# A change to a kernel

A Trainium2 kernel in raw Bass. Each change is traced through the code before it is run; then its result is given, and at the end why.

## The inputs

From the reference program:

~~~python
kernel_name = 'mk_flamingo_gated_d2_seqx_r8_1d5e99'
~~~

The reference program's inputs, by name, type and shape:

~~~text
x: float32 [64, 64, 128]
ctx_1024: float32 [64, 64, 128]
mask_BxS2_bk0: bool [64, 64]
g_xattn: float32 [2]
g_ffn: float32 [2]
L0_xattn_ln_x_g: float32 [128]
L0_xattn_ln_x_b: float32 [128]
L0_xattn_ln_l_g: float32 [128]
L0_xattn_ln_l_b: float32 [128]
L0_xattn_q_gamma: float32 [64]
L0_xattn_k_gamma: float32 [64]
L0_xattn_W_q: float32 [128, 128]
L0_xattn_W_kv: float32 [128, 256]
L0_xattn_W_out: float32 [128, 128]
L0_xattn_b_out: float32 [128]
L0_ffn_norm_g: float32 [128]
L0_ffn_norm_b: float32 [128]
L0_ffn_slot_g: float32 [128]
L0_ffn_slot_b: float32 [128]
L0_ffn_scale: float32 [1]
L0_ffn_slot_embeds: float32 [16, 64, 128]
L0_ffn_Wg: float32 [16, 128, 256]
L0_ffn_bg: float32 [16, 256]
L0_ffn_Wu: float32 [16, 128, 256]
L0_ffn_bu: float32 [16, 256]
L0_ffn_Wd: float32 [16, 256, 128]
L0_ffn_bd: float32 [16, 128]
L1_xattn_gamma_media: float32 [128]
L1_xattn_beta_media: float32 [128]
L1_xattn_gamma_lat: float32 [128]
L1_xattn_beta_lat: float32 [128]
L1_xattn_Wq: float32 [128, 1024]
L1_xattn_bq: float32 [1024]
L1_xattn_Wkv: float32 [128, 2048]
L1_xattn_bkv: float32 [2048]
L1_xattn_Wo: float32 [1024, 128]
L1_xattn_bo: float32 [128]
L1_ffn_router_w: float32 [8, 128]
L1_ffn_w_gate: float32 [8, 256, 128]
L1_ffn_w_up: float32 [8, 256, 128]
L1_ffn_w_down: float32 [8, 128, 256]
~~~

## The kernel

This version passes the check below. Parts that the changes do not touch are left out, as marked.

~~~python
from contextlib import ExitStack
import concourse.bass as bass
from concourse import mybir
F32 = mybir.dt.float32
F32R = mybir.dt.float32r
U8 = mybir.dt.uint8
U32 = mybir.dt.uint32
ALU = mybir.AluOpType
ACT = mybir.ActivationFunctionType
AX = mybir.AxisListType
P = 128
BATCHES = 64
SEQ = 64
D = 128
PAIRS = BATCHES // 2
OB = 8
OP = OB // 2
OT = OB * SEQ
OCTETS = BATCHES // OB
# ... lines 20 to 22 left out
def need(eng, sem, count):
    if isinstance(count, int) and count <= 0:
        return
    eng.wait_ge(sem, count)
# ... lines 27 to 34 left out
def has_core(o):
    return not (isinstance(o, int) and o < 0)
def has_head(o):
    return not (isinstance(o, int) and o >= OCTETS - 1)
def column(vector):
    return vector.rearrange("(d a) -> d a", a=1)
def all_rows(vector):
    return vector.partition_broadcast(P)
def over(ap, n, at):
    ap = ap.unsqueeze(at)
# ... lines 45 to 50 stand in the diff
        sb = self.sb(keep)
        self.x = sb("x", [P, PAIRS, D])
        self.bn = sb("x_bn", [P, PAIRS, 6])
        self.stats = sb("x_stats", [P, PAIRS, 2])
        self.inv = sb("x_inv", [P, PAIRS])
        self.cstats = sb("ctx_stats", [P, PAIRS, 2])
        self.cinv = sb("ctx_inv", [P, PAIRS])
        self.ident = sb("ident", [P, P])
        self.gates = sb("gates", [P, 4])
        self.stored = keep.enter_context(nc.semaphore("out_stored"))
    def sb(self, ctx):
        def make(name, shape, dt=F32):
            return ctx.enter_context(self.nc.sbuf_tensor(name, shape, dt))
        return make
    def bank(self, ctx, name, shape=None, banks=1):
        shape = shape or [P, 512 * banks]
        return ctx.enter_context(self.nc.psum_tensor(name, shape, F32))
# ... lines 68 to 77 left out
def product3(pe, out, stationary, moving, start=True, stop=True, **more):
    pe.matmul(out, stationary[0], moving[0], start=start, stop=False, **more)
    pe.matmul(out, stationary[0], moving[1], start=False, stop=False, **more)
    return pe.matmul(out, stationary[1], moving[0], start=False, stop=stop, **more)
def tokens(ap):
    return ap.rearrange("(p b) n d -> (b n) p d", b=2)
def stage_start(c):
    nc, ins = c.nc, c.ins
    with ExitStack() as ctx:
        sb, sem = c.sb(ctx), c.sem(ctx)
# ... lines 88 to 92 left out
        def _(sp):
# ... lines 94 to 96 left out
            for g in range(4):
                src = ins["g_ffn" if g % 2 else "g_xattn"][g // 2:g // 2 + 1]
                sp.dma_start(graw[:, g:g + 1], src.partition_broadcast(P)).then_inc(gate_loaded, 16)
        @block.gpsimd
        def _(pool):
            pool.memset(c.ident[:], 0.0).then_inc(zeroed, 1)
# ... lines 103 to 115 left out
def stage_attention0(c):
    nc, ins = c.nc, c.ins
    HEADS, DH = 2, 64
    with ExitStack() as ctx:
        sb, sem = c.sb(ctx), c.sem(ctx)
# ... lines 121 to 131 left out
        bias = sb("mask_bias", [P, BATCHES * SEQ], F32R)
        ones = sb("ones_row0", [P, P], F32R)
        xh, ch = sb("x_hat0", [P, OP, D]), sb("ctx_hat0", [P, OP, D])
# ... lines 135 to 148 left out
        fresh = sb("x_fresh0", [P, OP, D])
        bn = sb("bn_a", [P, OP, 6])
        X, K = c.bank(ctx, "psX", [P, OB, P], 2), c.bank(ctx, "psK", [P, OB // 2, 2 * D], 2)
        S, T = c.bank(ctx, "psS", [P, OB, P], 2), c.bank(ctx, "psT", [P, OB, P], 2)
# ... lines 153 to 156 left out
        s = {n: sem("a_" + n) for n in names.split()}
# ... lines 158 to 206 left out
        def _(dve):
# ... lines 208 to 221 left out
            def finish(o):
                need(dve, s["out_proj"], o + 1)
                need(dve, s["x_biased"], o + 1)
                xo = c.x[:, bass.ds(4 * o, OP), :]
                dve.scalar_tensor_tensor(fresh[:], T[:, 0:OP, :], c.gates[:, 0:1], xo, ALU.mult, ALU.add
                                         ).then_inc(s["x_new"], 1)
                keep_fresh(c, dve, o, fresh, bn, s["x_new"], s["bn"])
# ... lines 229 to 290 left out
        def _(act):
# ... lines 292 to 297 left out
            def body(o, par):
                h = o + 1
                if has_head(o):
# ... lines 301 to 303 left out
                    act.activation(kvin[:, :, SEQ:P], X[:, OP:OB, :].rearrange("p t (b n) -> p (t b) n", b=2),
                                   ACT.Identity, bias=cols[:, 3:4], scale=cols[:, 2:3]).then_inc(s["kv_in"], 1)
                    act.activation(lat[:], X[:, OP:OB, :], ACT.Identity, bias=cols[:, 3:4], scale=cols[:, 2:3]
                                   ).then_inc(s["kv_in"], 1)
                    act.activation(kvin[:, :, 0:SEQ], X[:, 0:OP, :].rearrange("p t (b n) -> p (t b) n", b=2),
                                   ACT.Identity, bias=cols[:, 1:2], scale=cols[:, 0:1]).then_inc(s["kv_in"], 1)
                if has_core(o):
                    for g in range(2):
                        r = half_of(g)
                        need(act, s["shifted"], 2 * o + g + 1)
                        act.activation(pr[:, r, :], pr[:, r, :], ACT.Exp).then_inc(s["exped"], 1)
                if has_head(o):
# ... lines 316 to 319 left out
                    act.copy(kv[1 - par][:, 0:OB // 2, :], K[:]).then_inc(s["kv_copied"], 1)
# ... lines 321 to 323 left out
                    act.copy(q[:], X[:, 0:OP, :]).then_inc(s["q_copied"], 1)
                if has_head(o):
                    need(act, s["kv_proj"], 2 * h + 2)
                    act.copy(kv[1 - par][:, OB // 2:OB, :], K[:]).then_inc(s["kv_copied"], 1)
                if has_core(o):
                    need(act, s["pt"], o + 1)
                    need(act, s["av"], o)
                    for g in range(2):
                        act.copy(pT[:, half_of(g), :], T[:, half_of(g), :]).then_inc(s["probsT"], 1)
# ... lines 333 to 337 left out
                if has_core(o):
# ... lines 339 to 341 left out
                    act.copy(oT[DH:P, :, :], S[DH:P, :, SEQ:P]).then_inc(s["oT_ready"], 1)
                if has_head(o):
                    need(act, s["kt"], h + 1)
                    need(act, s["sim"], 2 * (h - 1))
                    act.activation(kT[1 - par][:], X[:], ACT.Identity, scale=gam[:, 1:2]).then_inc(s["kT_ready"], 1)
# ... lines 347 to 356 left out
        def _(pe):
            pe.wait_ge(s["wq_loaded"], 48)
            def body(o, par):
                h = o + 1
                if has_head(o):
# ... lines 362 to 368 left out
                    last.then_inc(s["tx"], 1)
                if has_core(o):
                    need(pe, s["kT_ready"], o + 1)
                    need(pe, s["qT_ready"], o + 1)
                    if isinstance(o, int) and o == 0:
                        pe.wait_ge(s["ones_ready"], 3)
# ... lines 375 to 414 left out
                if has_head(o):
# ... lines 416 to 422 left out
                    for p in range(OP):
                        last = pe.transpose(K[:, p // 2, (p % 2) * D:(p % 2 + 1) * D], qn[:, p, :], c.ident[:])
                    last.then_inc(s["qt"], 1)
            walk(pe, body)
def stage_experts0(c):
    nc, ins = c.nc, c.ins
    E, F = 16, 2 * P
# ... lines 430 to 444 stand in the diff
        bcol = sb("b_cols", [P, 2, EH])
        ng, nb = sb("norm_g", [P, D]), sb("norm_b", [P, D])
# ... lines 447 to 461 stand in the diff
        eo = [sb(f"expert_out{i}", [P, OP, D]) for i in range(2)]
        fresh, bn = sb("x_fresh1", [P, OP, D]), sb("bn_b", [P, OP, 6])
        G = [c.bank(ctx, f"psG{i}") for i in range(2)]
        U = [c.bank(ctx, f"psU{i}") for i in range(2)]
        OUT, DN = c.bank(ctx, "psOut", [P, OP, D]), c.bank(ctx, "psDown", [P, OP, D])
# ... lines 467 to 477 stand in the diff
        work = gel[0][:, 0:2 * PAIRS].rearrange("p (a t) -> p a t", a=2)
        sbn = gel[1][:, 0:6 * CH].rearrange("p (t n) -> p t n", n=6)
        se_raw = hid[0][:].rearrange("p a (b d) -> p (a b) d", d=D)
        se_hat = hid[1][:].rearrange("p a (b d) -> p (a b) d", d=D)
# ... lines 482 to 487 stand in the diff
                         .rearrange("(c p) d -> p c d", p=P)).then_inc(s["slots_loaded"], 16)
            for n, name in enumerate(("slot_g", "slot_b")):
                sp.dma_start(slot_cols[:, n:n + 1], column(ins["L0_ffn_" + name])).then_inc(s["vecs_loaded"], 16)
            sp.dma_start(slot_cols[:, 2:3], all_rows(ins["L0_ffn_scale"])).then_inc(s["vecs_loaded"], 16)
            sp.dma_start(ng[:], all_rows(ins["L0_ffn_norm_g"])).then_inc(s["vecs_loaded"], 16)
            sp.dma_start(nb[:], all_rows(ins["L0_ffn_norm_b"])).then_inc(s["vecs_loaded"], 16)
            for n, name in enumerate(("bg", "bu")):
                sp.dma_start(b_rows[:, n, :], ins["L0_ffn_" + name].rearrange("e (h f) -> (e h) f", h=2)
                             ).then_inc(s["rows_loaded"], 16)
            sp.dma_start(wg_raw[:], ins["L0_ffn_Wg"].rearrange("e d f -> d e f")).then_inc(s["wg_loaded"], 16)
            sp.dma_start(wu_raw[:], ins["L0_ffn_Wu"].rearrange("e d f -> d e f")).then_inc(s["wu_loaded"], 16)
            sp.dma_start(wd[:], ins["L0_ffn_Wd"].rearrange("e (h f) o -> f e h o", h=2)).then_inc(s["wd_loaded"], 16)
            for e in range(2):
                sp.dma_start(bd[e * SEQ:(e + 1) * SEQ, :, :],
                             ins["L0_ffn_bd"].rearrange("(c e) d -> e c d", e=2)[e].partition_broadcast(SEQ)
# ... lines 503 to 514 stand in the diff
                        need(pool, s["tx"], o)
                        t = xn[1 - par]
# ... lines 517 to 524 stand in the diff
        @block.vector
        def _(dve):
            x_stats(c, dve, s["aggr"])
            dve.wait_ge(s["slots_loaded"], 16)
            for t in range(CH):
                dve.bn_stats(sbn[:, t, :], se_raw[:, t, :]).then_inc(s["slot_bn"], 1)
            for t in range(CH):
                dve.wait_ge(s["slot_bn"], t + 1)
                dve.bn_aggr(sst[:, t, :], sbn[:, t, :]).then_inc(s["slot_aggr"], 1)
            dve.wait_ge(s["slot_aggr"], CH)
            norm_scales(dve, work, [(c.stats, True), (sst, False)], s["inv_a"])
            dve.wait_ge(s["inv_b"], 2)
            dve.reciprocal(c.inv[:], work[:, 0, 0:PAIRS]).then_inc(s["inv_done"], 1)
            dve.reciprocal(sinv[:], work[:, 1, 0:CH]).then_inc(s["inv_done"], 1)
            dve.wait_ge(s["inv_done"], 2)
            for t in range(CH):
                dve.tensor_scalar(se_hat[:, t, :], se_raw[:, t, :], sst[:, t, 0:1], sinv[:, t:t + 1],
                                  ALU.subtract, ALU.mult).then_inc(s["slot_hat"], 1)
            dve.wait_ge(s["b_t"], 1)
            dve.tensor_copy(bcol[:], DN[:, 0, 0:2 * EH]).then_inc(s["b_ready"], 1)
# ... lines 545 to 553 stand in the diff
                q = 4 * k + 2 * e + half
                need(dve, s["up"], q + 1)
                need(dve, s["gelu"], q + 1)
                need(dve, s["down"], 2 * k)
                dve.scalar_tensor_tensor(hid[e][:, half, :], U[half][:], bcol[:, 1, 4 * ch + 2 * e + half:][:, 0:1],
                                         gel[half][:], ALU.add, ALU.mult).then_inc(s["hidden"], 1)
            def expert_out(k, g, ch):
                need(dve, s["down"], 2 * k + g + 1)
# ... lines 562 to 594 stand in the diff
                            t = 4 * (o + 1) + p
# ... lines 596 to 604 stand in the diff
                        need(dve, s["up"], 4 * k)
                        for b in range(2):
                            hi, lo = (sl[i][n][:].rearrange("p e (t b) n -> p e t b n", b=2)[:, :, :, b, :] for n in (0, 1))
# ... lines 608 to 643 stand in the diff
                act.wait_ge(s["inv_a"], n + 1)
                act.activation(work[:, n, 0:wide], work[:, n, 0:wide], ACT.Sqrt).then_inc(s["inv_b"], 1)
            act.wait_ge(s["slot_gb"], 1)
            act.wait_ge(s["slot_tx"], 1)
            act.activation(se_T, M[:].rearrange("p a n -> p (a n)"), ACT.Identity, bias=slot_gb[:, 1:2],
                           scale=slot_gb[:, 0:1]).then_inc(s["slot_T"], 1)
# ... lines 650 to 658 stand in the diff
                q = 4 * k + 2 * e + half
                need(act, s["gate"], q + 1)
# ... lines 661 to 685 stand in the diff
                        need(act, s["sl_lo"], k)
                        for b in range(2):
# ... lines 688 to 708 stand in the diff
            pe.wait_ge(s["rows_loaded"], 32)
            for n in range(2):
                last = pe.transpose(DN[:, 0, n * EH:(n + 1) * EH], b_rows[:, n, :], c.ident[0:EH, 0:EH])
            last.then_inc(s["b_t"], 1)
            pe.wait_ge(s["slot_hat"], CH)
            for t in range(CH):
                last = pe.transpose(M[:, t // OP, (t % OP) * P:(t % OP + 1) * P], se_hat[:, t, :], c.ident[:])
            last.then_inc(s["slot_tx"], 1)
            pe.wait_ge(s["slot_lo"], 1)
# ... lines 718 to 723 stand in the diff
                need(pe, s["sl_lo"], k + 1)
                x = [sl[ch % 2][n][:, e, :, :].rearrange("p b n -> p (b n)") for n in (0, 1)]
                cols = slice(half * P, (half + 1) * P)
                need(pe, s["gelu"], q - 1)
                product3(pe, G[half][:], [w[:, 2 * ch + e, cols] for w in wg], x).then_inc(s["gate"], 1)
                need(pe, s["hidden"], q - 1)
                product3(pe, U[half][:], [w[:, 2 * ch + e, cols] for w in wu], x).then_inc(s["up"], 1)
            def down(k, g, ch):
                need(pe, s["eo_ready"], 2 * k + g)
                for half in range(2):
                    need(pe, s["hidden"], 4 * k + 3 + half)
                    for j in range(OP):
                        b = OP * g + j
                        for e in range(2):
                            last = pe.matmul(DN[e * SEQ:(e + 1) * SEQ, j, :], hid[e][:, half, b * SEQ:(b + 1) * SEQ],
                                             wd[:, 2 * ch + e, half, :], start=(half == 0 and j == 0), stop=(half == 1),
                                             skip_group_check=True)
                last.then_inc(s["down"], 1)
            def combine(k, g, ch, o=None):
                need(pe, s["eo_ready"], 2 * k + g + 1)
                if g == 0:
                    need(pe, s["ct_ready"], k + 1)
                first = ch == 0 and g == 0
                if first:
# ... lines 748 to 780 stand in the diff
                        need(pe, s["sl_lo"], k + 1)
                        e = eb[i][:].rearrange("p (t b) n -> p t (b n)", b=2)
# ... lines 783 to 836 stand in the diff
    H = 8
    HP = H // 2
    SCALE = float(D) ** -0.5
    with ExitStack() as ctx:
        sb, sem = c.sb(ctx), c.sem(ctx)
# ... lines 842 to 845 left out
        a = [sb(f"A_{n}", [P, H, D], F32R) for n in ("hi", "lo")]
# ... lines 847 to 854 left out
        xh, ch = sb("x_hat2", [P, OP, D]), sb("ctx_hat2", [P, OP, D])
        kvT = [sb(f"kv_inT{i}", [P, OB, P]) for i in range(2)]
        kvN = [sb(f"kv_in2_{i}", [P, OB, D]) for i in range(2)]
        lat = [sb(f"latents_{n}", [P, OB, SEQ], F32R) for n in ("hi", "lo")]
# ... lines 859 to 863 left out
        fresh, bn = sb("x_fresh2", [P, D]), sb("bn_c", [P, 6])
        S = [c.bank(ctx, f"psS{i}", [P, HP, P]) for i in range(2)]
        X = c.bank(ctx, "psX2", [P, OB, P], 2)
        Q, T = c.bank(ctx, "psQ"), c.bank(ctx, "psT2", [P, HP, P])
        Y, O = c.bank(ctx, "psY"), c.bank(ctx, "psO2")
        WX = [(X[:, 0:HP, :], X[:, HP:H, :]), (S[0][:], S[1][:]), (T[:], Q[:].rearrange("p (h d) -> p h d", h=HP))]
# ... lines 870 to 876 left out
        def exists(o, j, back):
            return not isinstance(o, int) or 0 <= OB * o + j - back < BATCHES
# ... lines 879 to 890 left out
        def _(sp):
            sp.dma_start(b_rows[:, 0, :], ins["L1_xattn_bq"].rearrange("(h d) -> h d", h=H)).then_inc(s["rows_loaded"], 16)
            sp.dma_start(b_rows[:, 1, :], ins["L1_xattn_bkv"][H * D:2 * H * D].rearrange("(h d) -> h d", h=H)
                         ).then_inc(s["rows_loaded"], 16)
# ... lines 895 to 904 left out
        def _(pool):
            pool.wait_ge(s["b_ready"], 1)
            pool.tensor_copy(bv_all[:], over(b_cols[:, 1, :], P, 2)).then_inc(s["bv_ready"], 1)
            pool.wait_ge(s["bo_ready"], 1)
            pool.tensor_scalar(gbo[:], bo[:], c.gates[:, 2:3], None, ALU.mult).then_inc(s["gbo_ready"], 1)
            pool.wait_ge(s["gbo_ready"], 1)
            def slot(o, par, j):
                n = o * OB + j
                if exists(o, j, 1):
                    need(pool, s["row_inv"], n)
                    p = pr[(j - 1) % 4]
                    pool.tensor_tensor(p[:], p[:], over(rs[:], P, 2), ALU.mult).then_inc(s["normed"], 1)
                if j == 0 and has_head(o):
                    need(pool, s["x_hat"], o + 2)
                    xo = c.x[:, bass.ds(4 * (o + 1), OP), :]
                    pool.tensor_tensor(xo, xo, over(gbo[:], OP, 1), ALU.add).then_inc(s["x_biased"], 1)
# ... lines 921 to 928 left out
        def _(dve):
# ... lines 930 to 932 left out
            dve.reciprocal(c.inv[:], work[:, 0, :]).then_inc(s["inv_done"], 1)
            dve.wait_ge(s["inv_done"], 1)
            def hats(h):
# ... lines 936 to 940 left out
                last.then_inc(s["x_hat"], 1)
# ... lines 942 to 956 left out
            dve.tensor_copy(a_raw[:], X[:]).then_inc(s["a_raw"], 1)
            dve.wait_ge(s["cq_prod"], 1)
            dve.tensor_scalar(cq[:], Y[:, 0:H], SCALE, None, ALU.mult).then_inc(s["cq_ready"], 1)
            dve.wait_ge(s["a_hi"], 1)
            dve.tensor_tensor(a[1][:], a_raw[:], a[0][:].bitcast(F32), ALU.subtract).then_inc(s["a_lo"], 1)
            dve.wait_ge(s["b_prod"], 1)
            dve.tensor_copy(bh[:], X[:]).then_inc(s["bh_ready"], 1)
# ... lines 964 to 974 left out
                    dve.tensor_tensor(pr[j % 4][:], S[j % 2][:], over(nmax[j % 2][:], P, 2), ALU.add).then_inc(s["shifted"], 1)
# ... lines 976 to 995 left out
        def _(act):
# ... lines 997 to 1002 left out
            def q_out(o, par, h):
# ... lines 1004 to 1006 left out
                act.activation(qT[1 - par][:, :, h, :], Q[:].rearrange("p (b n) -> p b n", b=OB), ACT.Identity,
                               bias=cq[:, h:h + 1], scale=SCALE).then_inc(s["q_ready"], 1)
# ... lines 1009 to 1043 left out
        def _(pe):
# ... lines 1045 to 1049 left out
            for w in range(3):
                for h in range(H):
                    src = wq[:, h, :] if w == 0 else wkv[:, (w - 1) * H + h, :]
# ... lines 1053 to 1132 left out
def stage_experts1(c):
    nc, ins = c.nc, c.ins
    E, HALVES = 8, 2
    WB = E * HALVES // OP
    TAKEN = -3e38
    with ExitStack() as ctx:
        sb, sem = c.sb(ctx), c.sem(ctx)
        raw = [sb(f"w_{n}_raw1", [P, E * HALVES, P]) for n in ("gate", "up", "down")]
        wgu = [[sb(f"w_{n}T_{m}1", [P, E * HALVES, P], F32R) for m in ("hi", "lo")] for n in ("gate", "up")]
        wd = sb("w_downT1", [P, E * HALVES, D])
        r_raw = sb("router_raw", [E, D])
        rw = [sb(f"routerT_{m}", [P, E], F32R) for m in ("hi", "lo")]
        work = sb("inv_work3", [P, 1, PAIRS])
        xh = [sb(f"x_hat3_{i}", [P, OP, D]) for i in range(2)]
        lnT = [sb(f"x_normedT3_{m}", [P, OCTETS, OT], F32R) for m in ("hi", "lo")]
# ... lines 1148 to 1151 left out
        top, first = sb("top", [P, 2, PAIRS]), sb("first", [P, PAIRS])
# ... lines 1153 to 1156 left out
        G = [c.bank(ctx, f"psG3_{i}") for i in range(2)]
        U = [c.bank(ctx, f"psU3_{i}") for i in range(2)]
# ... lines 1159 to 1161 left out
        WX = [G[0], U[0], G[1], U[1]]
# ... lines 1163 to 1191 left out
        def _(dve):
# ... lines 1193 to 1199 left out
            def x_hat(o):
# ... lines 1201 to 1258 left out
            def add(o, e):
# ... lines 1260 to 1282 left out
        def _(act):
# ... lines 1284 to 1296 left out
            for k in range(3 * WB):
                act.wait_ge(s["wt"], k + 1)
                r = slice(k % WB * OP, (k % WB + 1) * OP)
                src = WX[k % 4][:].rearrange("p (a b) -> p a b", b=P)
# ... lines 1301 to 1317 left out
        def _(pe):
# ... lines 1319 to 1360 left out
            def down(o, e):
                q = E * o + e
                need(pe, s["hidden"], 2 * (q + 1))
                if isinstance(o, int) and q < 2:
                    pe.wait_ge(s["copied"], 1)
                need(pe, s["added"], q - 1)
                for t in range(OP):
                    for half in range(HALVES):
                        last = pe.matmul(Y[e % 2][:, t, :], hid[e % 2][:, half, t * P:(t + 1) * P],
                                         wd[:, HALVES * e + half, :], start=(half == 0), stop=(half == 1))
                last.then_inc(s["down"], 1)
# ... lines 1372 to 1388 left out
def keep_fresh(c, dve, o, fresh, bn, made, bn_done):
    need(dve, made, o + 1)
    for p in range(OP):
        dve.bn_stats(bn[:, p, :], fresh[:, p, :]).then_inc(bn_done, 1)
    dve.tensor_scalar(c.x[:, bass.ds(4 * o, OP), :], fresh[:], 1.0, None, ALU.mult)
    need(dve, bn_done, 4 * o + 4)
    dve.tensor_scalar(c.bn[:, bass.ds(4 * o, OP), :], bn[:], 1.0, None, ALU.mult)
# ... lines 1396 to 1408 left out
def kernel(**inputs):
# ... lines 1410 to 1414 left out
    for name, value in inputs.items():
        a = np.ascontiguousarray(value)
        arrays[f"in_{name}"] = a
        ins[name] = nc.dram_tensor(f"in_{name}", a.shape, mybir.dt.from_np(a.dtype), kind="ExternalInput").ap()
# ... lines 1419 to 1422 left out
~~~

## The check

Each version is built for the chip and then run in the instruction-level simulator with its race detector on. The run must end, and the outputs must be finite and agree with the reference within bounds. A version can fail by a data race, a semaphore race, a deadlock, NaN or inf, wrong values, a read of memory that it has not written, or a refusal by the build. The simulator fills memory that was never written with NaN and refuses most reads of bytes that still belong to an earlier tile.

## Change 1, to the kernel above

~~~diff
--- before.py
+++ after.py
@@ -45,6 +45,8 @@
     shape = list(ap.shape)
     shape[at] = n
     return ap.to_broadcast(shape)
+def lined_up(nc):
+    return (nc.sbuf_base + 31) // 32 * 32
 class Chip:
     def __init__(self, nc, ins, out, keep):
         self.nc, self.ins, self.out, self.keep = nc, ins, out, keep
@@ -430,15 +432,17 @@
     CH = E // 2
     EH = 2 * E
     LAST = CH * OCTETS - 1
+    EARLY = ((), (), (), (), (2,), (), (5,), (7,))
+    LATE = ((), (), (0,), (1,), (3,), (4,), (6,), ())
     with ExitStack() as ctx:
         sb, sem = c.sb(ctx), c.sem(ctx)
-        def pair(n):
-            at = (nc.sbuf_base + 31) // 32 * 32
-            return sb(n + "_raw", [P, E, F]), nc.alloc_sbuf_tensor_at(n + "_lo", [P, E, F], F32R, offset=at)
-        wg_raw, a_ = pair("w_gate")
-        wu_raw, b_ = pair("w_up")
-        wg = [sb("w_gate_hi", [P, E, F], F32R)[:], a_[:]]
-        wu = [sb("w_up_hi", [P, E, F], F32R)[:], b_[:]]
+        wg_hi, wu_hi = sb("w_gate_hi", [P, E, F], F32R), sb("w_up_hi", [P, E, F], F32R)
+        wg_at = lined_up(nc)
+        wg_raw = sb("w_gate_raw", [P, E, F])
+        wu_at = lined_up(nc)
+        wu_raw = sb("w_up_raw", [P, E, F])
+        wg = [wg_hi, nc.alloc_sbuf_tensor_at("w_gate_lo", [P, E, F], F32R, offset=wg_at)]
+        wu = [wu_hi, nc.alloc_sbuf_tensor_at("w_up_lo", [P, E, F], F32R, offset=wu_at)]
         wd = sb("w_down", [P, E, 2, D])
         seT = [sb(f"slotsT_{n}", [P, E * SEQ], F32R) for n in ("hi", "lo")]
         bd = sb("b_down", [P, CH, D])
@@ -447,15 +451,20 @@
         slot_cols = sb("slot_cols", [P, 3])
         slot_gb = sb("slot_gb", [P, 2])
         sst, sinv = sb("slot_stats", [P, CH, 2]), sb("slot_inv", [P, CH])
+        ones = sb("ones_col", [P, 1])
         xh = sb("x_hat1", [P, OP, D])
         xn = [sb(f"x_normed1_{i}", [P, OP, D]) for i in range(2)]
-        lnT = [[sb(f"x_normedT_{n}{i}", [P, OT], F32R) for n in ("hi", "lo")] for i in range(2)]
-        ca = [sb(f"combine{i}", [P, OP, E * SEQ]) for i in range(2)]
-        na, ra = sb("neg_max_c", [P, OP]), [sb(f"combine_inv{i}", [P, OP]) for i in range(2)]
+        lnT = [sb(f"x_normedT_{n}", [P, OT], F32R) for n in ("hi", "lo")]
+        raw = sb("logits0", [P, CH, OT])
+        nm = sb("neg_max_d", [P, CH, OB])
+        top = sb("top_over_chunks", [P, OT])
+        mtok, mb = sb("max_c", [P, OP]), sb("max_c_row", [P, OT])
         eb = [sb(f"dispatchT{i}", [P, OB, SEQ]) for i in range(2)]
-        nm, rb = sb("neg_max_d", [P, OB]), sb("dispatch_inv", [P, OB])
+        rb = sb("dispatch_inv", [P, OB])
         dn = sb("dispatch", [P, OP, P])
-        ct = [sb(f"combineT{i}", [P, OP, P]) for i in range(2)]
+        ct = [sb(f"combineT{i}", [P, OP, P]) for i in range(4)]
+        total = sb("combine_sum", [P, OP, P])
+        ra = sb("combine_inv", [P, OP])
         sl = [[sb(f"slots_{n}{i}", [P, 2, OB, SEQ], F32R) for n in ("hi", "lo")] for i in range(2)]
         gel = [sb(f"gelu{i}", [P, OT]) for i in range(2)]
         hid = [sb(f"hidden{i}", [P, 2, OT]) for i in range(2)]
@@ -467,11 +476,12 @@
         M = c.bank(ctx, "psM", [P, 2, 512], 2)
         M0 = M[:, 0, :]
         M1 = M[:, 1, :].rearrange("p (t s) -> p t s", t=OP)
-        names = ("wg_loaded wu_loaded wd_loaded slots_loaded vecs_loaded rows_loaded split_hi split_lo "
+        G0 = G[0][:].rearrange("p (t s) -> p t s", t=OP)
+        names = ("wg_loaded wu_loaded wd_loaded slots_loaded vecs_loaded rows_loaded split_hi split_lo ones_ready "
                  "aggr inv_a inv_b inv_done slot_bn slot_aggr slot_gb slot_hat slot_tx slot_T slot_hi slot_lo b_t b_ready "
-                 "x_hat x_scaled x_normed tx lnT_hi lnT_lo la la_max la_exp la_inv la_gated lb lb_max lb_shifted lb_exp "
-                 "lb_sum lb_inv eb_normed td d_ready ct_t ct_ready sl sl_hi sl_lo gate up gelu hidden down eo_ready "
-                 "combined x_new bn")
+                 "x_hat x_scaled x_normed tx lnT_hi lnT_lo lb lb_max raw top_t mtok mb mb_ready "
+                 "shifted eb_exp eb_sum eb_inv eb_normed td d_ready sl sl_hi sl_lo ct_sub ct_ready ct_summed "
+                 "den den_inv den_gated gate up gelu hidden down eo_ready combined x_new bn")
         s = {n: sem("b_" + n) for n in names.split()}
         block = ctx.enter_context(nc.Block())
         b_rows = eo[0][0:EH, 0:2, :]
@@ -482,6 +492,8 @@
         se_T = hid[0][:].rearrange("p a n -> p (a n)")
         def exists(o, ch, ahead):
             return not isinstance(o, int) or 0 <= CH * o + ch + ahead <= LAST
+        def score_bank(o, n):
+            return M0 if has_core(o) else (M0, M[:, 1, :], G[0][:], G[1][:])[n % 4]
         @block.sync
         def _(sp):
             sp.dma_start(se_raw, ins["L0_ffn_slot_embeds"].rearrange("e s d -> (e s) d")
@@ -503,12 +515,35 @@
                              ).then_inc(s["wd_loaded"], 16)
         @block.gpsimd
         def _(pool):
+            pool.memset(ones[:], 1.0).then_inc(s["ones_ready"], 1)
             pool.wait_ge(s["vecs_loaded"], 16 * 5)
             pool.tensor_scalar(slot_gb[:], slot_cols[:, 0:2], slot_cols[:, 2:3], None, ALU.mult
                                ).then_inc(s["slot_gb"], 1)
+            def shift_combine(o, ch):
+                k = o * CH + ch
+                need(pool, s["mb_ready"], o + 1)
+                need(pool, s["raw"], k + 1)
+                need(pool, s["combined"], 2 * (k - 3))
+                need(pool, s["ct_summed"], 7 * o + (ch - 3 if ch < 4 else max(ch - 4, 1)))
+                pool.tensor_tensor(ct[ch % 4][:].rearrange("p t n -> p (t n)"), raw[:, ch, :], mb[:], ALU.subtract
+                                   ).then_inc(s["ct_sub"], 1)
+            def sum_combine(o, ch):
+                k = o * CH + ch
+                need(pool, s["ct_ready"], k + 1)
+                if ch == 1:
+                    need(pool, s["den"], o)
+                else:
+                    need(pool, s["ct_summed"], 7 * o + ch - 1)
+                pool.tensor_tensor(total[:], ct[0][:] if ch == 1 else total[:], ct[ch % 4][:], ALU.add
+                                   ).then_inc(s["ct_summed"], 1)
             def body(o, par):
                 for ch in range(CH):
                     k = o * CH + ch
+                    if has_core(o):
+                        if ch == 0:
+                            shift_combine(o, 0)
+                        if ch < CH - 1:
+                            shift_combine(o, ch + 1)
                     if ch == 0 and has_head(o):
                         need(pool, s["x_hat"], o + 2)
                         need(pool, s["sl"], 8 * o)
@@ -517,8 +552,11 @@
                         pool.tensor_tensor(t[:], xh[:], over(ng[:], OP, 1), ALU.mult).then_inc(s["x_scaled"], 1)
                         need(pool, s["x_scaled"], o + 2)
                         pool.tensor_tensor(t[:], t[:], over(nb[:], OP, 1), ALU.add).then_inc(s["x_normed"], 1)
+                    if has_core(o):
+                        if ch < CH - 1:
+                            sum_combine(o, ch + 1)
                     if exists(o, ch, 2):
-                        need(pool, s["lb_inv"], k + 3)
+                        need(pool, s["eb_inv"], k + 3)
                         e = eb[ch % 2]
                         pool.tensor_tensor(e[:], e[:], over(rb[:], SEQ, 2), ALU.mult).then_inc(s["eb_normed"], 1)
             walk(pool, body)
@@ -545,9 +583,9 @@
             dve.wait_ge(s["slot_hi"], 1)
             dve.tensor_tensor(seT[1][:], se_T, seT[0][:].bitcast(F32), ALU.subtract).then_inc(s["slot_lo"], 1)
             dve.wait_ge(s["split_hi"], 1)
-            dve.tensor_tensor(wg[1], wg_raw[:], wg[0].bitcast(F32), ALU.subtract).then_inc(s["split_lo"], 1)
+            dve.tensor_tensor(wg[1][:], wg_raw[:], wg[0][:].bitcast(F32), ALU.subtract).then_inc(s["split_lo"], 1)
             dve.wait_ge(s["split_hi"], 2)
-            dve.tensor_tensor(wu[1], wu_raw[:], wu[0].bitcast(F32), ALU.subtract).then_inc(s["split_lo"], 1)
+            dve.tensor_tensor(wu[1][:], wu_raw[:], wu[0][:].bitcast(F32), ALU.subtract).then_inc(s["split_lo"], 1)
             dve.wait_ge(s["split_lo"], 2)
             dve.wait_ge(s["wd_loaded"], 48)
             def hidden(k, e, ch, half):
@@ -562,33 +600,30 @@
                 need(dve, s["combined"], 2 * k + g - 1)
                 dve.tensor_tensor(eo[g][:], DN[:], over(bd[:, ch, :], OP, 1), ALU.add
                                   ).then_inc(s["eo_ready"], 1)
-            def finish(o, par):
+            def column_max(o, n):
+                j = 8 * (o + 1) + n
+                need(dve, s["raw"], j + 1)
+                if n == 1:
+                    need(dve, s["top_t"], o + 1)
+                if n > 0:
+                    need(dve, s["lb_max"], j)
+                    dve.tensor_tensor(top[:], raw[:, 0, :] if n == 1 else top[:], raw[:, n, :], ALU.max)
+                dve.tensor_reduce(nm[:, n, :], raw[:, n, :].rearrange("p (b n) -> p b n", b=OB), AX.X, ALU.max,
+                                  negate=True).then_inc(s["lb_max"], 1)
+            def finish(o):
                 need(dve, s["combined"], 2 * CH * (o + 1))
                 need(dve, s["x_normed"], o + 1)
+                need(dve, s["den_gated"], o + 1)
                 for p in range(OP):
-                    last = dve.scalar_tensor_tensor(fresh[:, p, :], OUT[:, p, :], ra[par][:, p:p + 1],
+                    last = dve.scalar_tensor_tensor(fresh[:, p, :], OUT[:, p, :], ra[:, p:p + 1],
                                                     c.x[:, 4 * o + p, :], ALU.mult, ALU.add)
                 last.then_inc(s["x_new"], 1)
-                keep_fresh(c, dve, o, fresh, bn, s["x_new"], s["bn"])
             def body(o, par):
                 for ch in range(CH):
                     k = o * CH + ch
-                    if has_core(o):
-                        hidden(k, 0, ch, 0)
-                        if exists(o, ch, -1):
-                            expert_out(k - 1, 1, (ch - 1) % CH)
-                    if exists(o, ch, 2):
-                        e = eb[ch % 2]
-                        need(dve, s["lb"], k + 3)
-                        scores = M0.rearrange("p (b n) -> p b n", b=OB)
-                        dve.tensor_reduce(nm[:], scores, AX.X, ALU.max, negate=True).then_inc(s["lb_max"], 1)
-                        need(dve, s["lb_max"], k + 3)
-                        need(dve, s["td"], k + 1)
-                        dve.tensor_tensor(e[:], scores, over(nm[:], SEQ, 2), ALU.add).then_inc(s["lb_shifted"], 1)
-                    if has_core(o):
-                        hidden(k, 0, ch, 1)
-                        if ch == 0 and not (isinstance(o, int) and o == 0):
-                            finish(o - 1, 1 - par)
+                    done = ch == 0 and not (isinstance(o, int) and o <= 0)
+                    if has_core(o) and exists(o, ch, -1):
+                        expert_out(k - 1, 1, (ch - 1) % CH)
                     if ch == 0 and has_head(o):
                         need(dve, s["x_normed"], o + 1)
                         for p in range(OP):
@@ -596,9 +631,50 @@
                             last = dve.tensor_scalar(xh[:, p, :], c.x[:, t, :], c.stats[:, t, 0:1],
                                                      c.inv[:, bass.ds(t, 1)], ALU.subtract, ALU.mult)
                         last.then_inc(s["x_hat"], 1)
+                    if has_head(o):
+                        for n in EARLY[ch]:
+                            column_max(o, n)
+                    if has_core(o):
+                        hidden(k, 0, ch, 0)
+                        hidden(k, 0, ch, 1)
+                    if exists(o, ch, 2):
+                        n = (ch + 2) % CH
+                        need(dve, s["raw"], k + 3)
+                        need(dve, s["lb_max"], k + 3)
+                        need(dve, s["td"], k + 1)
+                        dve.tensor_tensor(eb[ch % 2][:], raw[:, n, :].rearrange("p (b n) -> p b n", b=OB),
+                                          over(nm[:, n, :], SEQ, 2), ALU.add).then_inc(s["shifted"], 1)
                     if has_core(o):
                         hidden(k, 1, ch, 0)
                         hidden(k, 1, ch, 1)
+                    if has_head(o):
+                        for n in LATE[ch]:
+                            column_max(o, n)
+                        if ch == 1:
+                            need(dve, s["lnT_hi"], o + 2)
+                            need(dve, s["lb"], 8 * (o + 1))
+                            dve.tensor_tensor(lnT[1][:], G[0][:], lnT[0][:].bitcast(F32), ALU.subtract
+                                              ).then_inc(s["lnT_lo"], 1)
+                        if ch == CH - 1:
+                            need(dve, s["top_t"], o + 2)
+                            need(dve, s["mb"], o + 1)
+                            dve.tensor_reduce(mtok[:], G0, AX.X, ALU.max).then_inc(s["mtok"], 1)
+                    if done:
+                        finish(o - 1)
+                    if has_core(o):
+                        expert_out(k, 0, ch)
+                    if has_core(o) and ch == CH - 1:
+                        need(dve, s["den"], o + 1)
+                        need(dve, s["x_new"], o)
+                        dve.reciprocal(ra[:], U[0][:, 0:OP]).then_inc(s["den_inv"], 1)
+                        need(dve, s["den_inv"], o + 1)
+                        dve.tensor_scalar(ra[:], ra[:], c.gates[:, 1:2], None, ALU.mult).then_inc(s["den_gated"], 1)
+                    if exists(o, ch, 2):
+                        need(dve, s["eb_exp"], k + 3)
+                        need(dve, s["eb_normed"], k + 2)
+                        dve.tensor_reduce(rb[:], eb[ch % 2][:], AX.X, ALU.add).then_inc(s["eb_sum"], 1)
+                        need(dve, s["eb_sum"], k + 3)
+                        dve.reciprocal(rb[:], rb[:]).then_inc(s["eb_inv"], 1)
                     if exists(o, ch, 1):
                         i = (ch + 1) % 2
                         need(dve, s["sl_hi"], k + 2)
@@ -608,36 +684,12 @@
                             last = dve.tensor_tensor(
                                 lo, M[:, b, :].rearrange("p (t e n) -> p e t n", t=OP, e=2), hi.bitcast(F32), ALU.subtract)
                         last.then_inc(s["sl_lo"], 1)
-                    if has_core(o):
-                        expert_out(k, 0, ch)
-                    if ch == 1 and has_head(o):
-                        need(dve, s["lnT_hi"], o + 2)
-                        need(dve, s["la"], 4 * o)
-                        need(dve, s["lb"], 8 * o)
-                        t = lnT[1 - par]
-                        dve.tensor_tensor(t[1][:], M0, t[0][:].bitcast(F32), ALU.subtract).then_inc(s["lnT_lo"], 1)
-                    if 2 <= ch < 2 + OP and has_head(o):
-                        p = ch - 2
-                        need(dve, s["la"], 4 * (o + 1) + p + 1)
-                        need(dve, s["la_exp"], 4 * (o + 1) + p)
-                        dve.tensor_reduce(na[:, p:p + 1], M[:].rearrange("p a n -> p (a n)"), AX.X, ALU.max, negate=True
-                                          ).then_inc(s["la_max"], 1)
-                        if p == OP - 1:
-                            need(dve, s["la_exp"], 4 * (o + 2))
-                            r = ra[1 - par]
-                            dve.reciprocal(r[:], r[:]).then_inc(s["la_inv"], 1)
-                            need(dve, s["la_inv"], o + 2)
-                            dve.tensor_scalar(r[:], r[:], c.gates[:, 1:2], None, ALU.mult).then_inc(s["la_gated"], 1)
-                    if exists(o, ch, 2):
-                        e = eb[ch % 2]
-                        need(dve, s["lb_exp"], k + 3)
-                        need(dve, s["eb_normed"], k + 2)
-                        dve.tensor_reduce(rb[:], e[:], AX.X, ALU.add).then_inc(s["lb_sum"], 1)
-                        need(dve, s["lb_sum"], k + 3)
-                        dve.reciprocal(rb[:], rb[:]).then_inc(s["lb_inv"], 1)
+                    if done:
+                        keep_fresh(c, dve, o - 1, fresh, bn, s["x_new"], s["bn"])
             walk(dve, body)
             expert_out(LAST, 1, CH - 1)
-            finish(OCTETS - 1, 1)
+            finish(OCTETS - 1)
+            keep_fresh(c, dve, OCTETS - 1, fresh, bn, s["x_new"], s["bn"])
         @block.scalar
         def _(act):
             for n, wide in enumerate((PAIRS, CH)):
@@ -650,9 +702,9 @@
             act.wait_ge(s["slot_T"], 1)
             act.copy(seT[0][:], se_T).then_inc(s["slot_hi"], 1)
             act.wait_ge(s["wg_loaded"], 16)
-            act.copy(wg[0], wg_raw[:]).then_inc(s["split_hi"], 1)
+            act.copy(wg[0][:], wg_raw[:]).then_inc(s["split_hi"], 1)
             act.wait_ge(s["wu_loaded"], 16)
-            act.copy(wu[0], wu_raw[:]).then_inc(s["split_hi"], 1)
+            act.copy(wu[0][:], wu_raw[:]).then_inc(s["split_hi"], 1)
             act.wait_ge(s["b_ready"], 1)
             act.wait_ge(s["split_lo"], 2)
             def gelu(k, e, ch, half):
@@ -661,25 +713,46 @@
                 need(act, s["hidden"], q - 1)
                 act.activation(gel[half][:], G[half][:], ACT.Gelu, bias=bcol[:, 0, 4 * ch + 2 * e + half:][:, 0:1]
                                ).then_inc(s["gelu"], 1)
+            def keep_raw(o, n):
+                j = 8 * (o + 1) + n
+                need(act, s["lb"], j + 1)
+                need(act, s["shifted"], j - 7)
+                need(act, s["ct_sub"], j - 7)
+                act.copy(raw[:, n, :], score_bank(o, n)).then_inc(s["raw"], 1)
+            def exp_combine(o, ch):
+                k = o * CH + ch
+                need(act, s["ct_sub"], k + 1)
+                act.activation(ct[ch % 4][:], ct[ch % 4][:], ACT.Exp).then_inc(s["ct_ready"], 1)
             def body(o, par):
                 for ch in range(CH):
                     k = o * CH + ch
                     i = (ch + 1) % 2
+                    if has_head(o):
+                        for n in EARLY[ch]:
+                            keep_raw(o, n)
                     if has_core(o):
-                        gelu(k, 0, ch, 0)
-                        gelu(k, 0, ch, 1)
+                        for e in range(2):
+                            for half in range(2):
+                                gelu(k, e, ch, half)
+                    if has_head(o):
+                        for n in LATE[ch]:
+                            keep_raw(o, n)
                     if exists(o, ch, 1):
                         need(act, s["td"], k + 2)
                         need(act, s["sl"], k + 1)
                         act.copy(dn[:], M1).then_inc(s["d_ready"], 1)
+                    if ch == 1 and has_head(o):
+                        need(act, s["tx"], o + 2)
+                        need(act, s["lb"], 8 * (o + 1))
+                        act.copy(lnT[0][:], G[0][:]).then_inc(s["lnT_hi"], 1)
+                    if exists(o, ch, 2):
+                        need(act, s["shifted"], k + 3)
+                        act.activation(eb[ch % 2][:], eb[ch % 2][:], ACT.Exp).then_inc(s["eb_exp"], 1)
                     if has_core(o):
-                        gelu(k, 1, ch, 0)
-                    if exists(o, ch, 1):
-                        need(act, s["ct_t"], k + 2)
-                        need(act, s["combined"], 2 * k)
-                        act.copy(ct[i][:], M1).then_inc(s["ct_ready"], 1)
-                    if has_core(o):
-                        gelu(k, 1, ch, 1)
+                        if ch == 0:
+                            exp_combine(o, 0)
+                        if ch < CH - 1:
+                            exp_combine(o, ch + 1)
                     if exists(o, ch, 1):
                         need(act, s["sl"], k + 2)
                         need(act, s["up"], 4 * k)
@@ -688,21 +761,10 @@
                             hi = sl[i][0][:].rearrange("p e (t b) n -> p e t b n", b=2)[:, :, :, b, :]
                             last = act.copy(hi, M[:, b, :].rearrange("p (t e n) -> p e t n", t=OP, e=2))
                         last.then_inc(s["sl_hi"], 1)
-                    if ch == 1 and has_head(o):
-                        need(act, s["tx"], o + 2)
-                        need(act, s["la"], 4 * o)
-                        need(act, s["lb"], 8 * o)
-                        act.copy(lnT[1 - par][0][:], M0).then_inc(s["lnT_hi"], 1)
-                    if exists(o, ch, 2):
-                        need(act, s["lb_shifted"], k + 3)
-                        act.activation(eb[ch % 2][:], eb[ch % 2][:], ACT.Exp).then_inc(s["lb_exp"], 1)
-                    if 2 <= ch < 2 + OP and has_head(o):
-                        p = ch - 2
-                        need(act, s["la_max"], 4 * (o + 1) + p + 1)
-                        need(act, s["ct_t"], 8 * o)
-                        need(act, s["x_new"], o)
-                        act.activation(ca[1 - par][:, p, :], M[:].rearrange("p a n -> p (a n)"), ACT.Exp,
-                                       bias=na[:, p:p + 1], accum_out=ra[1 - par][:, p:p + 1]).then_inc(s["la_exp"], 1)
+                    if ch == CH - 1 and has_head(o):
+                        need(act, s["mb"], o + 2)
+                        need(act, s["ct_sub"], 8 * (o + 1))
+                        act.copy(mb[:], G[1][:]).then_inc(s["mb_ready"], 1)
             walk(act, body)
         @block.tensor
         def _(pe):
@@ -718,6 +780,15 @@
             pe.wait_ge(s["b_ready"], 1)
             pe.wait_ge(s["split_lo"], 2)
             pe.wait_ge(s["wd_loaded"], 48)
+            pe.wait_ge(s["ones_ready"], 1)
+            def scores(o, n):
+                j = 8 * (o + 1) + n
+                need(pe, s["lnT_hi"], o + 2)
+                need(pe, s["lnT_lo"], o + 2)
+                back = 1 if has_core(o) else 4
+                need(pe, s["raw"], j + 1 - back)
+                product3(pe, score_bank(o, n), [w[:, n * P:(n + 1) * P] for w in seT], [w[:] for w in lnT]
+                         ).then_inc(s["lb"], 1)
             def gate_up(k, e, ch, half):
                 q = 4 * k + 2 * e + half
                 need(pe, s["sl_hi"], k + 1)
@@ -748,33 +819,34 @@
                     need(pe, s["x_new"], o)
                 for j in range(OP):
                     t, r = 2 * g + j // 2, slice(j % 2 * SEQ, (j % 2 + 1) * SEQ)
-                    last = pe.matmul(OUT[r, t, :], ct[ch % 2][:, t, r], eo[g][:, j, :], start=first and j < 2,
+                    last = pe.matmul(OUT[r, t, :], ct[ch % 4][:, t, r], eo[g][:, j, :], start=first and j < 2,
                                      stop=(ch == CH - 1), skip_group_check=True)
                 last.then_inc(s["combined"], 1)
             def body(o, par):
                 for ch in range(CH):
                     k = o * CH + ch
                     i = (ch + 1) % 2
+                    if has_head(o):
+                        for n in EARLY[ch]:
+                            need(pe, s["sl_hi"], k + 1)
+                            need(pe, s["sl_lo"], k + 1)
+                            scores(o, n)
                     if has_core(o):
-                        gate_up(k, 0, ch, 0)
-                        if exists(o, ch, -1):
-                            down(k - 1, 1, (ch - 1) % CH)
-                            combine(k - 1, 0, (ch - 1) % CH, o)
-                    if exists(o, ch, 2):
-                        need(pe, s["sl_hi"], k + 1)
-                        need(pe, s["sl_lo"], k + 1)
+                        if ch == 0:
+                            need(pe, s["mtok"], o + 1)
+                            need(pe, s["mb_ready"], o + 1)
+                            need(pe, s["den_inv"], o)
                         if ch == 2 and has_head(o):
                             need(pe, s["lnT_hi"], o + 2)
                             need(pe, s["lnT_lo"], o + 2)
-                        if 3 <= ch <= 6 and has_head(o):
-                            need(pe, s["la_exp"], 4 * (o + 1) + ch - 2)
-                        need(pe, s["lb_shifted"], k + 2)
-                        c2 = (ch + 2) % CH
-                        ln = lnT[par if ch < CH - 2 else 1 - par]
-                        product3(pe, M0, [w[:, c2 * P:(c2 + 1) * P] for w in seT], [w[:] for w in ln]
-                                 ).then_inc(s["lb"], 1)
-                    if has_core(o):
-                        gate_up(k, 0, ch, 1)
+                        for e in range(2):
+                            for half in range(2):
+                                gate_up(k, e, ch, half)
+                    if has_head(o):
+                        for n in LATE[ch]:
+                            scores(o, n)
+                    if has_core(o) and exists(o, ch, -1):
+                        combine(k - 1, 1, (ch - 1) % CH)
                     if exists(o, ch, 1):
                         need(pe, s["eb_normed"], k + 2)
                         need(pe, s["sl_hi"], k + 1)
@@ -783,54 +855,48 @@
                         for t in range(OP):
                             last = pe.transpose(M1[:, t, :], e[:, t, :], c.ident[:])
                         last.then_inc(s["td"], 1)
+                    if ch == 1 and has_head(o):
+                        need(pe, s["x_normed"], o + 2)
+                        need(pe, s["gelu"], 4 * k + 3)
+                        for t in range(OP):
+                            last = pe.transpose(G0[:, t, :], xn[1 - par][:, t, :], c.ident[:])
+                        last.then_inc(s["tx"], 1)
+                    if ch == CH - 1 and has_head(o):
+                        need(pe, s["lb_max"], 8 * (o + 2))
+                        need(pe, s["gelu"], 4 * k + 3)
+                        for t in range(OP):
+                            last = pe.transpose(G0[:, t, :], top[:, t * P:(t + 1) * P], c.ident[:])
+                        last.then_inc(s["top_t"], 1)
+                    if ch == CH - 1 and has_core(o):
+                        need(pe, s["ct_summed"], 7 * (o + 1))
+                        need(pe, s["hidden"], 4 * k + 3)
+                        for t in range(OP):
+                            last = pe.matmul(U[0][:, t:t + 1], total[:, t, :], ones[:], start=True, stop=True)
+                        last.then_inc(s["den"], 1)
                     if has_core(o):
-                        if exists(o, ch, -1):
-                            combine(k - 1, 1, (ch - 1) % CH)
-                        gate_up(k, 1, ch, 0)
+                        down(k, 0, ch)
                     if exists(o, ch, 1):
                         need(pe, s["d_ready"], k + 2)
-                        src = ca[par if ch < CH - 1 else 1 - par]
-                        c1 = (ch + 1) % CH
-                        if c1 == 0:
-                            need(pe, s["la_exp"], 4 * (o + 2))
-                        for t in range(OP):
-                            last = pe.transpose(M1[:, t, :], src[:, t, c1 * P:(c1 + 1) * P], c.ident[:])
-                        last.then_inc(s["ct_t"], 1)
-                    if has_core(o):
-                        gate_up(k, 1, ch, 1)
-                    if exists(o, ch, 1):
-                        need(pe, s["ct_ready"], k + 2)
-                        if exists(o, ch, 2):
-                            need(pe, s["lb_shifted"], k + 3)
+                        if has_head(o):
+                            n = 8 * (o + 1) + max(sum(EARLY[:ch + 1] + LATE[:ch + 1], ()), default=-1) + 1
+                            need(pe, s["raw"], n)
                         src = xn[par if ch < CH - 1 else 1 - par]
                         for b in range(OB):
                             r = slice((b % 2) * SEQ, (b % 2 + 1) * SEQ)
                             last = pe.matmul(M[:, b % 2, (b // 2) * P:(b // 2 + 1) * P], src[r, b // 2, :],
                                              dn[r, b // 2, :], start=True, stop=True)
                         last.then_inc(s["sl"], 1)
+                    if ch == CH - 1 and has_head(o):
+                        need(pe, s["mtok"], o + 2)
+                        need(pe, s["gelu"], 4 * k + 4)
+                        for t in range(OP):
+                            last = pe.matmul(G[1][:, t * P:(t + 1) * P], mtok[:, t:t + 1].to_broadcast([P, P]), c.ident[:],
+                                             start=True, stop=True)
+                        last.then_inc(s["mb"], 1)
                     if has_core(o):
-                        down(k, 0, ch)
-                    if ch == 1 and has_head(o):
-                        need(pe, s["x_normed"], o + 2)
-                        need(pe, s["sl_hi"], k + 2)
-                        need(pe, s["sl_lo"], k + 2)
-                        for t in range(OP):
-                            last = pe.transpose(M[:, 0, t * P:(t + 1) * P], xn[1 - par][:, t, :], c.ident[:])
-                        last.then_inc(s["tx"], 1)
-                    if 2 <= ch < 2 + OP and has_head(o):
-                        p = ch - 2
-                        need(pe, s["sl_hi"], k + 2)
-                        need(pe, s["sl_lo"], k + 2)
-                        need(pe, s["lnT_hi"], o + 2)
-                        need(pe, s["lnT_lo"], o + 2)
-                        need(pe, s["la_exp"], 4 * (o + 1) + p)
-                        for half in range(2):
-                            last = product3(pe, M[:, half, :], [w[:, p * P:(p + 1) * P] for w in lnT[1 - par]],
-                                            [w[:, half * 512:(half + 1) * 512] for w in seT])
-                        last.then_inc(s["la"], 1)
+                        down(k, 1, ch)
+                        combine(k, 0, ch, o)
             walk(pe, body)
-            down(LAST, 1, CH - 1)
-            combine(LAST, 0, CH - 1)
             combine(LAST, 1, CH - 1)
 def stage_attention1(c):
     nc, ins = c.nc, c.ins
~~~

### Trace

1. The diff, hunk by hunk:
- `lined_up(nc)` is added. The gate/up weights are re-laid: both `hi` tensors first, then each raw tensor, with a `lo` aliased at `wg_at` / `wu_at`. `EARLY` and `LATE` are schedule tables.
- Buffers: `ca`, `na`, the second `lnT` pair and the second `ra` go. `ones`, `raw`, `top`, `mtok`, `mb`, `total` come in; `nm` grows to 8 chunks and `ct` to 4 slots.
- The semaphore list changes; `G0` and `score_bank` are added.
- Pool: ones memset, `shift_combine`, `sum_combine`.
- DVE: `column_max`, a split `finish`, a reordered body, `mtok`, and the denominator.
- ACT: `keep_raw`, `exp_combine`, `mb` copy, and `lnT_hi` from G[0].
- PE: `scores`, transposes in G0, the `den` matmul in U[0], the `mb` matmul in G[1], and `down`/`combine` moved.

2. Layout. Per partition, `ca` frees 32 KiB and `lnT` 4 KiB. `raw` adds 16, `top` 2, `mb` 2, `ct` 4, `total` 2 KiB, so use falls by about 10 KiB. Does the later `alloc_sbuf_tensor_at` hit the wrong bytes? `wg_at` is taken just before `w_gate_raw`, `wu_at` just before `w_up_raw`; each `lo` covers its own raw. The subtract into `lo` waits for `split_hi`, so hi is read from raw first. Closed.

3. Mathematics. `scores` gives [slots, tokens] per chunk. `top` is the elementwise max over the chunks, its transpose puts tokens on partitions, and `mtok` reduces over slots. The matmul with stationary `mtok[:, t:t+1].to_broadcast([P, P])` and identity gives out[m,n] = mtok[n], since the Trainium skill (TensorE: Matmul & The Clock Gate) defines it as `lhsT.T @ rhs`. `total` against `ones` gives the per-token sum on token partitions, which is what `ra[:, p:p+1]` needs. The largest exponent is about 0, so the sum is at least about 1. Shapes agree: `raw[:, ch, :]`, `mb`, and the flattened `ct` are all [128,512].

4. Table order. ch2: 0; ch3: 1; ch4: 2 then 3; ch5: 4; ch6: 5 then 6; ch7: 7. The order 0..7 matches j = 8(o+1)+n on PE, ACT and DVE, with early before the gate/up work and late after it on each.

5. Prologue o=-1. Banks are n%4 of M0, M1, G[0], G[1], with `back` = 4. Score 4 needs raw 1, score 5 raw 2, score 7 raw 4. G[0] at ch1 holds the transposed x; score 2 waits `lnT_hi` and `lnT_lo` at 1. Can the ch7 transpose into M1 meet score 5 not yet copied? PE waits only `eb_normed` 1 there. That comes from `eb_inv` 1, issued by DVE at ch6 after `column_max(5)`, which waited `raw` 6. Closed transitively. `top_t` into G0 waits `lb_max` 8, hence `raw` 8; the slot matmul into both M banks waits `raw` 8 by its `max(sum(...))` expression.

6. Middle trip, o=3, M0. At ch2, k=26: the gate/up waits `sl_hi` and `sl_lo` 27, so chunk 26 has left M; late score 0 has j=32 and waits raw 32. The slot matmul then waits 8·4+0+1 = 33. At ch4, n=2 waits raw 34 and n=3 waits 35; the slot matmul waits 36. At ch0 the default -1 gives 32. M1 is written by the transpose and emptied under `d_ready`.

7. `raw` reuse. Does writing chunk 0 of octet 4 destroy octet 3 data? ACT waits `shifted` 32-7=25 and `ct_sub` 25, i.e. chunk 24 consumed by both. DVE's `top` read of raw[:,0] occurs at n=1, issued before the `shifted` of that chunk at ch6. n=7 waits 32 on both; those come at DVE ch5 and Pool ch6, before ACT ch7. `nm` is covered by the same raw wait.

8. `top` without its own increment. The next `top` update waits `lb_max` j; the reduce of n-1 follows the `top` write of n-1 in DVE's strict FIFO. The Trainium skill (VectorE: DVE Perf Modes) says the drain alone does not make a same-engine read-after-write safe; here a semaphore wait on a later DVE instruction stands between. n=1 waits `top_t` o+1, so the previous octet's transpose is over. Closed.

9. G and U banks. At ch1 the x transposes wait `gelu` 4k+3 (q=4k+2 read G[0]); the next G[0] use at ch2 waits both lnT semaphores. At ch7 `top_t` waits the same count, `mb` waits 4k+4, `den` waits `hidden` 4k+3. Body o+1 ch0 waits `mtok`, `mb_ready` at o+2 and `den_inv` at o+1, equal to the counts left by body o. Each `start=True` matmul of these is complete in itself, so clearing the bank's bits loses no partial sum. No two engines share such a bank unordered: `lnT_hi` precedes `lnT_lo` by wait.

10. `ct` with four slots. Chunk k overwrites k-4: `combined` 2(k-3) covers both combines. `ct_summed` for ch=2 is 7o-1 = 7(o-1)+6, chunk 6 of the previous octet; for ch=4 it is 7o+1, the sum that read `ct[0]`; for ch=7, 7o+3. `total` is first overwritten after `den` o, and each later add waits the previous one. `den` waits 7(o+1), the seventh sum. `mb` is rewritten after `ct_sub` 8(o+1).

11. Dispatch: for k+2 the subtract waits `td` k+1 (same parity slot); exp, sum, reciprocal and Pool product chain by k+3, and `rb` is protected by `eb_normed` k+2. The single `lnT` is rewritten after `lb` 8(o+1), all scores of the current octet.

12. Deadlock, ch7 of a middle octet. PE: score 7 (needs `raw` of 6), gate/up, combine(k-1,1) (DVE's first item supplies `eo_ready`), td (Pool did chunk k+1 at ch6), `top_t` (DVE `column_max(7)` precedes hidden), `den` (Pool summed chunk 7 at ch6), down(k,0). DVE: hidden, `mtok`, expert_out(k,0), reciprocal. PE then takes slots, `mb`, down(k,1), combine(k,0). ACT: raw, gelus, `dn`, exp, `sl_hi`, `mb`. No waiter precedes its supplier. Does ch0 `finish` block? It wants `combined` 16o; PE issues combine(k-1,1) after four gate/ups whose hidden work is ahead of `finish` on DVE. PE's combine(k,0) with `x_new` o comes later. Closed.

13. Down and expert outputs: down(k,1) waits `eo_ready` 2k+1, expert_out(k-1,1) waits `combined` 2k-2, hidden(k) waits `down` 2k. Totals at the end: down 128, combined 128 after the trailing combine(LAST,1), `den_gated` 8, `x_normed` 8. `finish(7)` and `keep_fresh(7)` follow. `ra` is rewritten only after `x_new` o.

14. Legality: Pool touches only SBUF (`raw`, `mb`, `ct`, `total`, `ones`). Matmul outputs stay within one bank. Every name used in printed lines is in the semaphore list; `ones` is written before PE's `ones_ready` wait. The body of `walk` is left out; the counts rest on the same (o, par) trips as the old body.

15. Weighing: no step leads to a failure. The riskiest new access is the ch7 prologue transpose into M1 over score 5, closed by `need(dve, s["raw"], j + 1)` in `column_max(5)` ahead of the subtract. Next is the reuse of `raw`, closed by the `shifted` and `ct_sub` waits at j-7. The forecast is a pass.

Verdict before the run: it passes the check (chance of passing: 86 in 100).

### Result

The version passed the check. It also gave the right result on a Trainium2 chip.

## Why change 1 passed

A near version failed with a data race:

~~~text
PsumBankConflict: PSUM bank conflict (core 0): Activation READ(psM) and the earlier DVE READ(psM) both use PSUM bank 6, partitions 0-31, and nothing orders them: the earlier instruction is DVE instruction #466 and engine Activation is only synchronized with DVE instructions through #465.
Prior Instruction I-2097 : DVE TensorReduce wait:S[b_lb]>=1 out=[dt.float32@neg_max_d_set:[[64, 128], [1, 8]]] in=[dt.float32@psM_set:[[1024, 128], [64, 8], [1, 64]]] op=AluOpType.max axis=AxisListType.X negate=True  update:S[b_lb_max]++1
[cut]
~~~

From that version to this one:

~~~diff
--- before.py
+++ after.py
@@ -525,5 +525,5 @@
                 need(pool, s["raw"], k + 1)
                 need(pool, s["combined"], 2 * (k - 3))
-                need(pool, s["ct_summed"], 7 * o + ch - 4)
+                need(pool, s["ct_summed"], 7 * o + (ch - 3 if ch < 4 else max(ch - 4, 1)))
                 pool.tensor_tensor(ct[ch % 4][:].rearrange("p t n -> p (t n)"), raw[:, ch, :], mb[:], ALU.subtract
                                    ).then_inc(s["ct_sub"], 1)
@@ -603,12 +603,11 @@
             def column_max(o, n):
                 j = 8 * (o + 1) + n
-                need(dve, s["lb"], j + 1)
+                need(dve, s["raw"], j + 1)
                 if n == 1:
                     need(dve, s["top_t"], o + 1)
-                    need(dve, s["raw"], j)
                 if n > 0:
                     need(dve, s["lb_max"], j)
-                    dve.tensor_tensor(top[:], raw[:, 0, :] if n == 1 else top[:], score_bank(o, n), ALU.max)
-                dve.tensor_reduce(nm[:, n, :], score_bank(o, n).rearrange("p (b n) -> p b n", b=OB), AX.X, ALU.max,
+                    dve.tensor_tensor(top[:], raw[:, 0, :] if n == 1 else top[:], raw[:, n, :], ALU.max)
+                dve.tensor_reduce(nm[:, n, :], raw[:, n, :].rearrange("p (b n) -> p b n", b=OB), AX.X, ALU.max,
                                   negate=True).then_inc(s["lb_max"], 1)
             def finish(o):
@@ -789,5 +788,4 @@
                 back = 1 if has_core(o) else 4
                 need(pe, s["raw"], j + 1 - back)
-                need(pe, s["lb_max"], j + 1 - back)
                 product3(pe, score_bank(o, n), [w[:, n * P:(n + 1) * P] for w in seT], [w[:] for w in lnT]
                          ).then_inc(s["lb"], 1)
@@ -883,5 +881,4 @@
                             n = 8 * (o + 1) + max(sum(EARLY[:ch + 1] + LATE[:ch + 1], ()), default=-1) + 1
                             need(pe, s["raw"], n)
-                            need(pe, s["lb_max"], n)
                         src = xn[par if ch < CH - 1 else 1 - par]
                         for b in range(OB):
~~~

The easiest place to break is the score bank. In the near version both `column_max` on DVE and `keep_raw` on Activation read `score_bank(o, n)`. Each waited for `lb` to reach `j + 1`, and for the first score every other wait in the two functions is skipped or has a count of zero or less, so nothing ordered the two reads. The message names an Activation READ of psM and the DVE TensorReduce that waits on `b_lb` >= 1 and writes `neg_max_d`, in bank 6. With `lb` at 1, that is the first score, chunk 0 in M0.

Now DVE waits `need(dve, s["raw"], j + 1)` and reads `raw[:, n, :]` in SBUF. `act.copy(raw[:, n, :], score_bank(o, n))` is the only reader of the score, and its increment of `raw` also orders the SBUF read. PE can therefore drop both `lb_max` waits: `raw` alone shows that the bank has been read, in `scores` and before the slot matmul. The first hunk is a separate change: it raises Pool's `ct_summed` wait by one for `ch` 0 to 4, which concerns the reuse of `ct` in SBUF and not the reported bank.

The rule comes from the message. The Trainium skill's PSUM page agrees: ScalarE and VectorE reads of one bank and quadrant collide even when both only read. In the version that passed, DVE no longer reads a score bank in `column_max` for any chunk. The chip run gave the right result.

The trace in hindsight. The forecast was right. Steps 5 to 7 did the deciding work: they recount the `raw` waits for each bank, and step 7 has DVE take `top` from `raw`. No step says outright that Activation is the only reader of a score bank. Step 9 tests shared banks only for the G and U uses, and step 15 ranks the ch7 transpose over score 5 as riskiest, although the near failure lay in the pair of reads by two engines. Step 14 rests on `walk`, which is left out; the passing run settles that for this case.

To carry over. When a change makes two engines consume one PSUM result, check whether both read the bank after the same producer wait; a read beside a read in one bank and quadrant still needs an order, or one engine must read an SBUF copy.
